# A change to a kernel

A Trainium2 kernel in raw Bass. Each change is traced through the code before it is run; then its result is given, and at the end why.

## The inputs

From the reference program:

~~~python
kernel_name = 'mk_seq_preln_d1_jaxref_r8_f9bb3d'
_drawn_inputs = setup_inputs
def setup_inputs(seed: int=0):
    np.random.seed(seed)
    _w = jnp.asarray
    def _L0_attn_setup():
        import jax, jax.numpy as jnp
        import numpy as np
        B, T, D, W = (2, 1024, 256, 128)
        PAD = -1.0
        key = jax.random.key(seed)
        k1, k2, k3 = jax.random.split(key, 3)
        x = jax.random.normal(k1, (B, T, D), jnp.float32)
        w_attn = jax.random.normal(k2, (3 * D, D), jnp.float32) * 0.02
        w_o = jax.random.normal(k3, (D, D), jnp.float32) * 0.02
        return {'x': x, 'w_attn': w_attn, 'w_o': w_o}
    _L0_attn_in = _L0_attn_setup()
    def _L0_ffn_setup():
        import jax, jax.numpy as jnp
        import numpy as np
        EPS = 1e-08
        def _quantize(w):
            gamma = jnp.mean(jnp.abs(w))
            return jnp.clip(jnp.round(w / (gamma + EPS)), -1.0, 1.0)
        def _bitlinear(x, w):
            return jnp.matmul(x, _quantize(w).T)
        key = jax.random.key(seed)
        k1, k2, k3, k4 = jax.random.split(key, 4)
        d, h = (256, 704)
        x = jax.random.normal(k1, (4, 256, d), dtype=jnp.float32)
        w1 = jax.random.normal(k2, (h, d), dtype=jnp.float32)
        w2 = jax.random.normal(k3, (h, d), dtype=jnp.float32)
        w3 = jax.random.normal(k4, (d, h), dtype=jnp.float32)
        return {'x': x, 'w1': w1, 'w2': w2, 'w3': w3}
    _L0_ffn_in = _L0_ffn_setup()
    _d = {'L0_attn_x': _L0_attn_in['x'], 'L0_attn_w_attn': _L0_attn_in['w_attn'], 'L0_attn_w_o': _L0_attn_in['w_o'], 'L0_ffn_w1': _L0_ffn_in['w1'], 'L0_ffn_w2': _L0_ffn_in['w2'], 'L0_ffn_w3': _L0_ffn_in['w3']}
    _x0 = _d['L0_attn_x']
    _d['L0_attn_x'] = jax.random.normal(jax.random.fold_in(jax.random.key(seed), 1), (8, 512, 256), dtype=_x0.dtype)
    del _x0
    return _d
def setup_inputs(seed=0):
    import zlib
    import numpy as np
    out = dict(_drawn_inputs(seed))
    spreads = {}
    factors = {'L0_attn_w_attn': 8.0, 'L0_attn_w_o': 8.0}
    for name, (base, spread) in spreads.items():
        noise = np.random.default_rng([zlib.crc32(name.encode()), seed]).standard_normal(out[name].shape)
        drawn = base * np.exp(spread * noise) if base else spread * noise
        out[name] = jnp.asarray(drawn.astype(out[name].dtype))
    for name, factor in factors.items():
        out[name] = (out[name] * factor).astype(out[name].dtype)
    return out
~~~

## The kernel

This version passes the check below. Parts that the changes do not touch are left out, as marked.

~~~python
from contextlib import ExitStack
import concourse.bass as bass
from concourse import mybir
P = 128
F32 = mybir.dt.float32
F32R = mybir.dt.float32r
BF16 = mybir.dt.bfloat16
ALU = mybir.AluOpType
ACT = mybir.ActivationFunctionType
AX_X = mybir.AxisListType.X
LN_EPS = 1e-5
QUANT_EPS = 1e-8
BIG = 3.4028234663852886e38
ZT, UV, SC, YA, XT, X2T = range(6)
A_USES = 12
FIRST_TURNS = {(0, XT): 0, (0, ZT): 2, (0, UV): 4, (1, XT): 6, (0, SC): 8, (1, ZT): 10, (0, YA): 12, (1, UV): 14,
               (0, X2T): 16}
FIRST_HIGHS = {(0, XT): 0, (0, ZT): 2, (0, UV): 4, (1, XT): 6, (1, ZT): 8, (1, UV): 10, (0, X2T): 12}
def turn_of(b, stage, last):
    if isinstance(b, int) and (b, stage) in FIRST_TURNS:
        return FIRST_TURNS[b, stage]
    if stage == XT:
        return b * A_USES - 2
    if stage == X2T:
        return b * A_USES + (10 if isinstance(b, int) and b == last else 12)
    return b * A_USES + 2 + 2 * stage
def highs_of(b, stage, last):
    if isinstance(b, int) and (b, stage) in FIRST_HIGHS:
# ... lines 29 to 34 left out
def build(nc, x, w_attn, w_o, w1, w2, w3, out):
    B, T, D = x.shape
    H = w1.shape[0]
    NB = T // P
    KD = D // P
    HC = H // P
    TAIL = H - HC * P
    assert NB == 4 and KD == 2 and TAIL == 64 and T == 512
    XB = NB * D
    NCH = 2 * HC + 1
    NU = HC + 1
    PS = 2
    WINDOW = float(P)
    x_dram = x.rearrange("b (j p) d -> p b j d", p=P)
    out_dram = out.rearrange("b (j p) d -> p b j d", p=P)
    with ExitStack() as ctx:
        def sb(name, shape, dt=F32):
            return ctx.enter_context(nc.sbuf_tensor(name, shape, dt))
        def bank(name):
            return ctx.enter_context(nc.psum_tensor(name, [P, 512], F32))
        def sem(name):
            return ctx.enter_context(nc.semaphore(name))
# ... lines 57 to 60 left out
        w12_n = sb("w12_n", [P, NCH, D])
# ... lines 62 to 64 left out
        above12, below12 = sb("above12", [P, NCH, D], BF16), sb("below12", [P, NCH, D], BF16)
# ... lines 66 to 71 left out
        thr, nthr = sb("thr", [P, 4]), sb("nthr", [P, 4])
        ident = sb("ident", [P, P])
        ident_bf, nident_bf = sb("ident_bf", [P, P], BF16), sb("nident_bf", [P, P], BF16)
        ones = sb("ones", [P, P])
        neg_half = sb("neg_half", [P, NB])
        cap01 = sb("cap01", [P, 2, 2, P])
        cap23 = sb("cap23", [P, 3, P])
        stats1, stats2 = sb("stats1", [P, NB, 6]), sb("stats2", [P, NB, 6])
        mv1, mv2 = sb("mv1", [P, NB, 2]), sb("mv2", [P, NB, 2])
        veps1, veps2 = sb("veps1", [P, NB]), sb("veps2", [P, NB])
        rstd1, rstd2 = sb("rstd1", [P, NB]), sb("rstd2", [P, NB])
        xn1, xn2 = sb("xn1", [P, NB, D]), sb("xn2", [P, NB, D])
# ... lines 84 to 92 left out
        hid_hi, hid_lo = sb("hid_hi", [P, HC, T], F32R), sb("hid_lo", [P, HC, T], F32R)
        tail_hi = sb("tail_hi", [TAIL, T], F32R)
        tail_st = sb("tail_st", [P, T], F32R)
        a_bank = [bank("a_bank0"), bank("a_bank1")]
        up_bank = [[bank(f"up{r}_{g}") for g in range(2)] for r in range(2)]
        d_bank = [bank("d_bank0"), bank("d_bank1")]
        prep_bank = [up_bank[0][0], up_bank[0][1], up_bank[1][0], up_bank[1][1]]
        x_loaded = sem("x_loaded")
        wat_loaded, wo_loaded, wv_loaded = sem("wat_loaded"), sem("wo_loaded"), sem("wv_loaded")
        w1_loaded, w2_loaded, w3_loaded = sem("w1_loaded"), sem("w2_loaded"), sem("w3_loaded")
        zeroed, consts_ready, caps_ready = sem("zeroed"), sem("consts_ready"), sem("caps_ready")
        comp_full = sem("comp_full")
        comp_hi, comp_done = sem("comp_hi"), sem("comp_done")
        wo_turned = sem("wo_turned")
        part_zeroed, part_ready = sem("part_zeroed"), sem("part_ready")
        total_ready, thr_ready = sem("total_ready"), sem("thr_ready")
        ternary_ready, below3_ready = sem("ternary_ready"), sem("below3_ready")
        tails_ready = sem("tails_ready")
        prep_full, prep_drained = sem("prep_full"), sem("prep_drained")
        stats1_done, mv1_ready, veps1_ready, rstd1_ready, xn1_ready = (
            sem("stats1_done"), sem("mv1_ready"), sem("veps1_ready"), sem("rstd1_ready"), sem("xn1_ready"))
        stats2_done, mv2_ready, veps2_ready, rstd2_ready, xn2_ready = (
            sem("stats2_done"), sem("mv2_ready"), sem("veps2_ready"), sem("rstd2_ready"), sem("xn2_ready"))
# ... lines 116 to 122 left out
        d_full, out_ready = sem("d_full"), sem("out_ready")
        stored = sem("stored")
        waits_alone = sem("waits_alone")
        block = ctx.enter_context(nc.Block())
        def wait_alone(eng, what, count):
            eng.wait_ge(what, count)
            eng.sem_inc(waits_alone, 1)
        nb12 = KD * NCH
        FILLS12 = [(0, 4), (NCH + 1, NCH + HC)] + [(4, 8), (8, 12)] + [(NCH + HC, NCH + HC + 4), (NCH + HC + 4, nb12)]
        N_FILLS = len(FILLS12) + KD * (HC + 1) // 4
        def fill_range(n):
            lo = 4 * (n - len(FILLS12))
            return FILLS12[n] if n < len(FILLS12) else (lo, lo + 4)
        def prep_bank_of(n):
            return prep_bank[n % 4] if n < len(FILLS12) else d_bank[(n - len(FILLS12)) % 2]
        def ternary_blocks(n):
            lo, hi = fill_range(n)
            if n < len(FILLS12):
                return [(above12[:, c, k * P:(k + 1) * P], below12[:, c, k * P:(k + 1) * P])
                        for k, c in (divmod(i, NCH) for i in range(lo, hi))]
            return [(above3[:, k, c * P:(c + 1) * P], below3[:, k, c * P:(c + 1) * P])
                    for c, k in (divmod(i, KD) for i in range(lo, hi))]
        def bank_of(b, stage, h):
            if isinstance(b, int) and (b, stage) == (1, XT):
                return prep_bank[2 + h]
            if isinstance(b, int) and (b, stage) == (0, X2T):
                return d_bank[h]
            return a_bank[h]
        def xT_of(b):
            return (x2T_hi, x2T_lo) if isinstance(b, int) and b == 0 else (xT_hi, xT_lo)
        def low_of(n):
            if n < HC:
                return hid_lo[:, n, :], hid[:, n % 2, :], hid_hi[:, n, :]
            return tail_st[0:TAIL, :], hid[0:TAIL, n % 2, :], tail_hi[0:TAIL, :]
        def xblk(b, j, n=1):
            return xs[:, bass.ds(b * XB + j * D, n * D)]
        @block.sync
        def _(sp):
            sp.dma_start(xblk(0, 0, NB).rearrange("p (j d) -> p j d", j=NB), x_dram[:, 0]).then_inc(x_loaded, 16)
            sp.wait_ge(x_loaded, 16)
            sp.dma_start(w12_n[:, 0:HC, :], w1[0:HC * P, :].rearrange("(c p) d -> p c d", p=P)).then_inc(w1_loaded, 16)
            sp.dma_start(w12_n[TAIL:P, 2 * HC, :], w1[HC * P:H, :]).then_inc(w1_loaded, 16)
            sp.dma_start(xblk(1, 0, NB).rearrange("p (j d) -> p j d", j=NB), x_dram[:, 1]).then_inc(x_loaded, 16)
            sp.dma_start(w12_n[:, HC:2 * HC, :], w2[0:HC * P, :].rearrange("(c p) d -> p c d", p=P)).then_inc(w2_loaded, 16)
            sp.dma_start(w12_n[0:TAIL, 2 * HC, :], w2[HC * P:H, :]).then_inc(w2_loaded, 16)
            sp.dma_start(w3_n[:, :, :], w3.rearrange("(c p) h -> p c h", p=P)).then_inc(w3_loaded, 16)
            with sp.Fori(2, B) as i:
                sp.wait_ge(x_loaded, 16 * i)
                dst = xs[:, bass.ds(i * XB, XB)].rearrange("p (j d) -> p j d", j=NB)
                src = x_dram[:, bass.ds(i, 1)].rearrange("p o j d -> p (o j) d")
                sp.dma_start(dst, src).then_inc(x_loaded, 16)
            with sp.Fori(0, B) as i:
                sp.wait_ge(out_ready, 2 * i + 2)
                dst = out_dram[:, bass.ds(i, 1)].rearrange("p o j d -> p (o j) d")
                src = xs[:, bass.ds(i * XB, XB)].rearrange("p (j d) -> p j d", j=NB)
                sp.dma_start(dst, src).then_inc(stored, 16)
            sp.wait_ge(stored, 16 * B)
        @block.tensor
        def _(pe):
            def a_take(b, stage, h, need=None):
                if isinstance(b, int) and (b, stage) in ((1, XT), (0, X2T)):
                    return bank_of(b, stage, h)
                if isinstance(b, int) and (b, stage) == (0, SC):
                    drained = turn_of(b, UV, B - 1) + h + 1
                    pe.wait_ge(a_drained, drained)
                    return a_bank[h]
                drained = turn_of(b, stage, B - 1) + h - 1
                if need is not None:
                    b0 = b if isinstance(b, int) else 3
                    if turn_of(b0, need, B - 1) + 2 > turn_of(b0, stage, B - 1) + h - 1:
                        drained = turn_of(b, need, B - 1) + 2
                if not (isinstance(drained, int) and drained <= 0):
                    pe.wait_ge(a_drained, drained)
                return a_bank[h]
            def turn(b, stage, xn, xn_ready):
                for k in range(KD):
                    bk = a_take(b, stage, k)
                    for j in range(NB):
                        if k == 0:
                            pe.wait_ge(xn_ready, b * NB + j + 1)
                        last = pe.transpose(bk[:, j * P:(j + 1) * P], xn[:, j, k * P:(k + 1) * P], ident[:, :])
                    last.then_inc(a_full, 1)
            def three(out_ap, terms):
                n = len(terms) * 3
                at = 0
                for lh, ll, rh, rl in terms:
                    for l, r in ((lh, rh), (lh, rl), (ll, rh)):
                        last = pe.matmul(out_ap, l, r, start=(at == 0), stop=(at == n - 1))
                        at += 1
                return last
            def z_products(b):
                x_hi, x_lo = xT_of(b)
                for m in range(KD):
                    bk = a_take(b, ZT, m, need=XT)
                    ms = slice(m * P, (m + 1) * P)
                    three(bk[:, :], [(m_hi[:, k, ms], m_lo[:, k, ms], x_hi[:, k, :], x_lo[:, k, :])
                                     for k in range(KD)]).then_inc(a_full, 1)
            def u_products(b):
                x_hi, x_lo = xT_of(b)
                for h in range(2):
                    bk = a_take(b, UV, h)
                    for j in (2 * h, 2 * h + 1):
                        js = slice(j * P, (j + 1) * P)
                        last = three(bk[:, (j % 2) * D:(j % 2 + 1) * D],
                                     [(x_hi[:, k, js], x_lo[:, k, js], wvo_hi[:, k, :], wvo_lo[:, k, :])
                                      for k in range(KD)])
                    last.then_inc(a_full, 1)
# ... lines 230 to 239 left out
            AT = {(0, 0): (0, 0), (0, 1): (0, P), (1, 1): (0, 2 * P), (1, 2): (0, 3 * P),
# ... lines 241 to 247 left out
                        for j in ([i - 1] if i else []) + [i]:
                            g, c = AT[(j, i)]
                            terms.append((at_hi[:, g, c:c + P], at_lo[:, g, c:c + P], u_hi[:, j, :], u_lo[:, j, :]))
                        last = three(bk[:, (i % 2) * D:(i % 2 + 1) * D], terms)
                    last.then_inc(a_full, 1)
            def up(b, n):
                if n == 0:
                    pe.wait_ge(a_drained, turn_of(b, X2T, B - 1) + 2)
                if not (isinstance(b, int) and b == 0 and n < 2):
                    pe.wait_ge(hid_ready, b * NU + n - 1)
                chunks = [n, HC + n] if n < HC else [2 * HC]
                for g, c in enumerate(chunks):
                    at = 0
# ... lines 261 to 265 left out
                last.then_inc(up_full, 1)
            def down(b, n, tokens=range(NB)):
                if isinstance(b, int) and b == B - 1 and n >= NU - 2:
                    pe.wait_ge(hid_lo_last, n - (NU - 2) + 1)
                else:
                    pe.wait_ge(hid_lo_ready, b * NU + n + 1)
                if n == HC:
                    pe.wait_ge(hid_hi_ready, b * (NU + 1) + NU + 1)
                for j in tokens:
                    if n == 0 and j % 2 == 0 and not (isinstance(b, int) and b == 0):
                        pe.wait_ge(out_ready, b * 2 + j // 2 - 1)
                    js = slice(j * P, (j + 1) * P)
                    parts = [hid_hi[:, n, js], hid_lo[:, n, js]] if n < HC else [tail_st[:, js]]
                    for q, part in enumerate(parts):
                        last = pe.matmul(d_bank[j // 2][:, (j % 2) * D:(j % 2 + 1) * D], part, w3T[:, n, :],
                                         start=(n == 0 and j % 2 == 0 and q == 0), stop=(n == NU - 1 and q == len(parts) - 1),
                                         skip_group_check=True)
                    if n == NU - 1 and j % 2 == 1:
                        last.then_inc(d_full, 1)
            def turn_ternary(ns):
                for n in ns:
                    if n >= 4:
                        pe.wait_ge(prep_drained, n - 3 if n < len(FILLS12) + 2 else n - 1)
                    for q, (hi, lo) in enumerate(ternary_blocks(n)):
                        o = prep_bank_of(n)[:, q * P:(q + 1) * P]
                        pe.matmul(o, hi, ident_bf[:, :], start=True, stop=False)
                        last = pe.matmul(o, lo, nident_bf[:, :], start=False, stop=True)
                    last.then_inc(prep_full, 1)
            def compose(bk, lhs, rhs):
                for k in range(KD):
                    for c in range(KD):
                        last = pe.matmul(bk[:, k * D:(k + 1) * D], lhs(c)[:, k * P:(k + 1) * P], rhs(c),
                                         start=(c == 0), stop=(c == KD - 1))
                last.then_inc(comp_full, 1)
            def abs_sum(w):
                c0, c1 = w * PS, (w + 1) * PS
                pe.wait_ge(part_ready, c1)
                pe.matmul(d_bank[1][:, c0:c1], ones[:, :], abs_part[:, c0:c1], start=True, stop=True).then_inc(comp_full, 1)
            pe.wait_ge(zeroed, 3)
            for _ in range(20):
                pe.matmul(prep_bank[0][:, 0:P], ones[:, :], ones[:, :], start=True, stop=True)
            pe.wait_ge(wat_loaded, 16)
            compose(d_bank[0], lambda c: wat[:, c, :], lambda c: wat[:, KD + c, :])
            pe.wait_ge(consts_ready, 1)
            pe.wait_ge(wo_loaded, 16)
            for e in range(KD):
                for c in range(KD):
# ... lines 313 to 322 left out
            pe.wait_ge(comp_done, 2)
            u_products(0)
            turn(1, XT, xn1, xn1_ready)
            abs_sum(1)
            scores(0)
            z_products(1)
            attend(0)
            abs_sum(2)
            u_products(1)
            pe.wait_ge(consts_ready, 3)
            pe.wait_ge(ternary_ready, 2)
            turn_ternary((0, 1))
            pe.wait_ge(ternary_ready, 4)
            turn_ternary((2,))
            pe.wait_ge(total_ready, 3)
            turn(0, X2T, xn2, xn2_ready)
            pe.wait_ge(tails_ready, 2)
            turn_ternary(range(3, len(FILLS12)))
            pe.wait_ge(prep_drained, len(FILLS12))
            def step(a, f, ahead, begun=False):
                if not begun:
                    z_products(a)
                up(f, 0)
                if not begun:
                    u_products(a)
                if begun:
                    pe.wait_ge(ternary_ready, 6)
                    pe.wait_ge(below3_ready, 2)
                    turn_ternary((len(FILLS12), len(FILLS12) + 1))
                up(f, 1)
                if begun:
                    turn_ternary((len(FILLS12) + 2,))
                up(f, 2)
                scores(a)
                up(f, 3)
                up(f, 4)
                attend(a)
                if begun:
                    pe.wait_ge(prep_drained, N_FILLS)
                down(f, 0)
                up(f, 5)
                if ahead:
                    turn(a + 1, XT, xn1, xn1_ready)
                down(f, 1)
                down(f, 2)
                down(f, 3)
                turn(a, X2T, xn2, xn2_ready)
                down(f, 4)
                down(f, 5)
            step(1, 0, True, begun=True)
            with pe.Fori(2, B - 1) as i:
                step(i, i - 1, True)
            step(B - 1, B - 2, False)
            last = B - 1
# ... lines 377 to 387 left out
        def _(act):
            def high_pair(b, stage, dst, halves=range(2)):
                for h in halves:
                    act.wait_ge(a_full, turn_of(b, stage, B - 1) + h + 1)
                    act.activation(dst(h), bank_of(b, stage, h)[:, :], ACT.Copy).then_inc(a_hi, 1)
            def x_high(b):
                high_pair(b, XT, lambda k: xT_of(b)[0][:, k, :])
            def z_high(b):
                high_pair(b, ZT, lambda m: z_hi[:, m, :])
            def u_high(b, halves=range(2)):
                high_pair(b, UV, lambda h: u_hi[:, 2 * h:2 * h + 2, :].rearrange("p j d -> p (j d)"), halves)
            def x2_high(b):
                high_pair(b, X2T, lambda k: x2T_hi[:, k, :])
            def squares(b, h):
                cols = slice(0, 512) if h == 0 else slice(P, 512)
                act.wait_ge(a_drained, turn_of(b, SC, B - 1) + h + 1)
                if not (isinstance(b, int) and b == 0):
                    act.wait_ge(at_lo_ready, b * 2 + h - 1)
                act.activation(sc_sq[:, h, cols], sc_pos[:, h, cols], ACT.Square, scale=1.0 / WINDOW).then_inc(sq_ready, 1)
                act.activation(at_hi[:, h, cols], sc_pos[:, h, cols], ACT.Square, scale=1.0 / WINDOW).then_inc(at_hi_ready, 1)
# ... lines 408 to 416 left out
            def hid_high(b, n):
                act.wait_ge(hid_ready, b * NU + n + 1)
                if n < HC:
                    act.activation(hid_hi[:, n, :], hid[:, n % 2, :], ACT.Copy).then_inc(hid_hi_ready, 1)
                else:
                    act.activation(tail_hi[0:TAIL, :], hid[0:TAIL, n % 2, :], ACT.Copy).then_inc(hid_hi_ready, 1)
            def tail_stack(b):
                act.activation(tail_st[TAIL:P, :], hid[0:TAIL, HC % 2, :], ACT.Copy).then_inc(hid_hi_ready, 1)
            def drain_ternary(ns):
                for n in ns:
                    act.wait_ge(prep_full, n + 1)
                    lo, hi = fill_range(n)
                    dst = w12T[:, :, :, :].rearrange("p k c q -> p (k c q)") if n < len(FILLS12) else \
                        w3T[:, :, :].rearrange("p c d -> p (c d)")
                    act.activation(dst[:, lo * P:hi * P], prep_bank_of(n)[:, 0:(hi - lo) * P], ACT.Copy)\
                       .then_inc(prep_drained, 1)
            def abs_sums(col, c, n, rows):
                act.activation(above12[rows, c:c + n, :].rearrange("p c d -> p (c d)"),
                               w12_n[rows, c:c + n, :].rearrange("p c d -> p (c d)"), ACT.Abs,
                               accum_out=abs_part[rows, col:col + 1]).then_inc(part_ready, 1)
            act.dma_start(wat[:, 0:2 * KD, :], w_attn[0:2 * D, :].rearrange("(c p) d -> p c d", p=P)).then_inc(wat_loaded, 16)
# ... lines 438 to 440 left out
            act.wait_ge(comp_full, 1)
            act.activation(m_hi[:, :, :].rearrange("p k d -> p (k d)"), d_bank[0][:, :], ACT.Copy).then_inc(comp_hi, 1)
            act.wait_ge(comp_full, 2)
            act.activation(woT[:, :, :].rearrange("p k d -> p (k d)"), d_bank[1][:, :], ACT.Copy).then_inc(wo_turned, 1)
            x_high(0)
            act.wait_ge(part_zeroed, 1)
            act.wait_ge(w1_loaded, 32)
            abs_sums(0, 0, HC, slice(0, P))
            act.wait_ge(comp_full, 3)
            act.activation(wvo_hi[:, :, :].rearrange("p k d -> p (k d)"), d_bank[0][:, :], ACT.Copy).then_inc(comp_hi, 1)
            abs_sums(1, 2 * HC, 1, slice(TAIL, P))
            z_high(0)
# ... lines 453 to 455 left out
            abs_sums(PS + 1, 2 * HC, 1, slice(0, TAIL))
            u_high(0, (1,))
            x_high(1)
            squares(0, 0)
            squares(0, 1)
            z_high(1)
            act.wait_ge(w3_loaded, 16)
            for k in range(KD):
                act.activation(above3[:, k, 0:H], w3_n[:, k, :], ACT.Abs, accum_out=abs_part[:, 2 * PS + k:2 * PS + k + 1])\
                   .then_inc(part_ready, 1)
            u_high(1)
            drain_ternary((0, 1))
            x2_high(0)
            drain_ternary(range(2, len(FILLS12)))
            def step(a, f, ahead, begun=False):
                if not begun:
                    z_high(a)
                gates(f, 0)
                if not begun:
                    u_high(a, (0,))
                hid_high(f, 0)
                if not begun:
                    u_high(a, (1,))
                if begun:
                    drain_ternary((len(FILLS12), len(FILLS12) + 1))
                for n in (1, 2):
                    gates(f, n)
                    hid_high(f, n)
                    if begun and n == 1:
                        drain_ternary((len(FILLS12) + 2,))
                squares(a, 0)
                squares(a, 1)
                for n in (3, 4):
                    gates(f, n)
                    hid_high(f, n)
                gates(f, 5)
                if ahead:
                    x_high(a + 1)
                hid_high(f, 5)
                tail_stack(f)
                x2_high(a)
# ... lines 497 to 510 left out
        def _(dve):
            def block_stats(b, stats, stats_done, blocks=range(NB)):
                for j in blocks:
                    dve.bn_stats(stats[:, j, :], xblk(b, j)).then_inc(stats_done, 1)
            def moments(b, stats, stats_done, mv, mv_ready, blocks=range(NB)):
                wait_alone(dve, stats_done, b * NB + blocks[-1] + 1)
                for j in blocks:
                    dve.bn_aggr(mv[:, j, :], stats[:, j, :]).then_inc(mv_ready, 1)
            def normalise(b, mv, rstd, rstd_ready, xn, xn_ready, blocks=range(NB), pieces=1):
                dve.wait_ge(rstd_ready, b * pieces + blocks[0] * pieces // NB + 1)
                for j in blocks:
                    dve.tensor_scalar(xn[:, j, :], xblk(b, j), mv[:, j, 0:1], rstd[:, j:j + 1],
                                      ALU.subtract, ALU.mult).then_inc(xn_ready, 1)
            def low(b, stage, h, hi, dst):
                dve.wait_ge(a_hi, highs_of(b, stage, B - 1) + h + 1)
                dve.tensor_tensor(dst, bank_of(b, stage, h)[:, :], hi.bitcast(F32), ALU.subtract).then_inc(a_drained, 1)
            def x_low(b):
                for k in range(KD):
                    low(b, XT, k, xT_of(b)[0][:, k, :], xT_of(b)[1][:, k, :])
            def z_low(b, chunks=range(KD)):
                for m in chunks:
                    low(b, ZT, m, z_hi[:, m, :], z_lo[:, m, :])
            def u_low(b, halves=range(2)):
                for h in halves:
                    hs = slice(2 * h, 2 * h + 2)
                    low(b, UV, h, u_hi[:, hs, :].rearrange("p j d -> p (j d)"),
                        u_lo[:, hs, :].rearrange("p j d -> p (j d)"))
            def x2_low(b):
                for k in range(KD):
                    low(b, X2T, k, x2T_hi[:, k, :], x2T_lo[:, k, :])
            def mask(b, h):
                dve.wait_ge(a_full, turn_of(b, SC, B - 1) + h + 1)
                if not (isinstance(b, int) and b == 0):
                    dve.wait_ge(at_hi_ready, b * 2 + h - 1)
                cap = cap01[:, :, :, :].rearrange("p a c q -> p (a c q)") if h == 0 else \
                    cap23[:, :, :].rearrange("p a q -> p (a q)")
                cols = slice(0, 512) if h == 0 else slice(P, 512)
                dve.scalar_tensor_tensor(out=sc_pos[:, h, cols], in0=a_bank[h][:, cols], scalar=0.0, in1=cap,
                                         op0=ALU.max, op1=ALU.min).then_inc(a_drained, 1)
            def add_attention(b):
                for h in range(2):
                    dve.wait_ge(a_full, turn_of(b, YA, B - 1) + h + 1)
                    dve.tensor_tensor(xblk(b, 2 * h, 2), a_bank[h][:, :], xblk(b, 2 * h, 2), ALU.add).then_inc(a_drained, 1)
                    if h == 1:
                        moments(b, stats2, stats2_done, mv2, mv2_ready, (0, 1))
                    wait_alone(dve, a_drained, turn_of(b, YA, B - 1) + h + 1)
                    block_stats(b, stats2, stats2_done, (2 * h, 2 * h + 1))
                moments(b, stats2, stats2_done, mv2, mv2_ready, (2, 3))
            def hidden(b, n):
                dve.wait_ge(gate_ready, b * NU + n + 1)
                if not (isinstance(b, int) and b == 0 and n < 2):
                    dve.wait_ge(hid_lo_ready, b * NU + n - 1)
                if n == HC % 2 and not (isinstance(b, int) and b == 0):
                    dve.wait_ge(hid_hi_ready, b * (NU + 1))
                rows = slice(0, P) if n < HC else slice(0, TAIL)
                dve.tensor_tensor(hid[rows, n % 2, :], up_bank[n % 2][1 if n < HC else 0][rows, :], gate[rows, n % 2, :],
                                  ALU.mult).then_inc(hid_ready, 1)
            def add_ffn(b):
                for h in range(2):
                    dve.wait_ge(d_full, b * 2 + h + 1)
                    dve.tensor_tensor(xblk(b, 2 * h, 2), d_bank[h][:, :], xblk(b, 2 * h, 2), ALU.add).then_inc(out_ready, 1)
            dve.memset(abs_part[:, :], 0.0).then_inc(part_zeroed, 1)
            dve.wait_ge(x_loaded, 16)
            block_stats(0, stats1, stats1_done)
            moments(0, stats1, stats1_done, mv1, mv1_ready)
            normalise(0, mv1, rstd1, rstd1_ready, xn1, xn1_ready)
            dve.wait_ge(comp_hi, 1)
            dve.tensor_tensor(m_lo[:, :, :].rearrange("p k d -> p (k d)"), d_bank[0][:, :],
                              m_hi[:, :, :].rearrange("p k d -> p (k d)").bitcast(F32), ALU.subtract).then_inc(comp_done, 1)
            x_low(0)
            dve.wait_ge(x_loaded, 32)
            block_stats(1, stats1, stats1_done)
            moments(1, stats1, stats1_done, mv1, mv1_ready)
            dve.wait_ge(comp_hi, 2)
            dve.tensor_tensor(wvo_lo[:, :, :].rearrange("p k d -> p (k d)"), d_bank[0][:, :],
                              wvo_hi[:, :, :].rearrange("p k d -> p (k d)").bitcast(F32), ALU.subtract).then_inc(comp_done, 1)
            def thresholds(w, tail_rows=None):
                dve.wait_ge(comp_full, 4 + w)
                dve.tensor_reduce(abs_total[:, w:w + 1], d_bank[1][:, w * PS:(w + 1) * PS], AX_X, ALU.add)\
                   .then_inc(total_ready, 1)
                dve.wait_ge(total_ready, w + 1)
                half_mean, half_eps = 0.5 / (H * D), 0.5 * QUANT_EPS
                for t, sign in ((thr, 1.0), (nthr, -1.0)):
                    for rows, c in [(slice(0, P), w)] + ([(tail_rows, 3)] if tail_rows else []):
                        dve.tensor_scalar(t[rows, c:c + 1], abs_total[rows, w:w + 1], sign * half_mean, sign * half_eps,
                                          ALU.mult, ALU.add).then_inc(thr_ready, 1)
            def compare(out, src, t, c, op):
                dve.tensor_scalar(out, src, t[:, c:c + 1], None, op).then_inc(ternary_ready, 1)
            z_low(0, (0,))
            thresholds(0, slice(TAIL, P))
            z_low(0, (1,))
            normalise(1, mv1, rstd1, rstd1_ready, xn1, xn1_ready)
            u_low(0, (0,))
            dve.wait_ge(thr_ready, 4)
            compare(above12[:, 0:HC, :], w12_n[:, 0:HC, :], thr, 0, ALU.is_gt)
            u_low(0, (1,))
            x_low(1)
            thresholds(1, slice(0, TAIL))
            compare(below12[:, 0:HC, :], w12_n[:, 0:HC, :], nthr, 0, ALU.is_lt)
            dve.wait_ge(caps_ready, 4)
            mask(0, 0)
            dve.wait_ge(thr_ready, 8)
            compare(above12[:, HC:2 * HC, :], w12_n[:, HC:2 * HC, :], thr, 1, ALU.is_gt)
            mask(0, 1)
            z_low(1, (0,))
            compare(below12[:, HC:2 * HC, :], w12_n[:, HC:2 * HC, :], nthr, 1, ALU.is_lt)
            z_low(1, (1,))
            add_attention(0)
            thresholds(2)
            normalise(0, mv2, rstd2, rstd2_ready, xn2, xn2_ready, (0, 1), 2)
            normalise(0, mv2, rstd2, rstd2_ready, xn2, xn2_ready, (2, 3), 2)
            u_low(1)
            x2_low(0)
            dve.wait_ge(thr_ready, 10)
            compare(above3[:, :, 0:H], w3_n[:, :, :], thr, 2, ALU.is_gt)
            compare(above3[:, :, H:H3], w3_n[:, :, HC * P:H], thr, 2, ALU.is_gt)
            def step(a, f, ahead, begun=False):
                if not begun:
                    z_low(a)
                hidden(f, 0)
                if ahead:
                    wait_alone(dve, x_loaded, 16 * a + 32)
                    block_stats(a + 1, stats1, stats1_done)
                    moments(a + 1, stats1, stats1_done, mv1, mv1_ready)
                if not begun:
                    u_low(a)
                hidden(f, 1)
                if ahead:
                    normalise(a + 1, mv1, rstd1, rstd1_ready, xn1, xn1_ready)
                hidden(f, 2)
                mask(a, 0)
                mask(a, 1)
                hidden(f, 3)
                hidden(f, 4)
                add_attention(a)
                normalise(a, mv2, rstd2, rstd2_ready, xn2, xn2_ready, (0, 1), 2)
                hidden(f, 5)
                normalise(a, mv2, rstd2, rstd2_ready, xn2, xn2_ready, (2, 3), 2)
                if ahead:
                    x_low(a + 1)
                x2_low(a)
                add_ffn(f)
            step(1, 0, True, begun=True)
            with dve.Fori(2, B - 1) as i:
# ... lines 655 to 660 left out
                dve.wait_ge(hid_hi_ready, last * (NU + 1) + n + 1)
                o, i, h = low_of(n)
                dve.tensor_tensor(o, i, h.bitcast(F32), ALU.subtract).then_inc(hid_lo_last, 1)
            add_ffn(last)
        @block.gpsimd
        def _(pool):
            def inv_std(n, mv, mv_ready, veps, veps_ready, rstd, rstd_ready, pieces, piece):
                js = slice(piece * NB // pieces, (piece + 1) * NB // pieces)
                wait_alone(pool, mv_ready, n * (NB // pieces) + NB // pieces)
                pool.tensor_scalar(veps[:, js], mv[:, js, 1], LN_EPS, None, ALU.add).then_inc(veps_ready, 1)
                pool.wait_ge(veps_ready, n + 1)
                pool.tensor_tensor(rstd[:, js], veps[:, js], neg_half[:, js], ALU.pow).then_inc(rstd_ready, 1)
            def inv_std1(b):
                inv_std(b, mv1, mv1_ready, veps1, veps1_ready, rstd1, rstd1_ready, 1, 0)
            def inv_std2(b):
                for piece in range(2):
                    inv_std(b * 2 + piece, mv2, mv2_ready, veps2, veps2_ready, rstd2, rstd2_ready, 2, piece)
            def hid_low(b, n):
                pool.wait_ge(hid_hi_ready, b * (NU + 1) + n + 1)
                o, i, h = low_of(n)
                pool.tensor_tensor(o, i, h.bitcast(F32), ALU.subtract).then_inc(hid_lo_ready, 1)
            def at_low(b):
                for h in range(2):
# ... lines 684 to 688 left out
            pool.memset(ident[:, :], 0.0).then_inc(zeroed, 1)
            pool.memset(neg_half[:, :], -0.5).then_inc(zeroed, 1)
            pool.memset(ones[:, :], 1.0).then_inc(zeroed, 1)
            pool.wait_ge(zeroed, 3)
            pool.affine_select(out=ident[:, :], in_=ident[:, :], compare_op=ALU.not_equal, fill=1.0, base=0,
                               pattern=[[-1, P]], channel_multiplier=1).then_inc(consts_ready, 1)
            inv_std1(0)
            pool.memset(cap01[:, :, :, :], BIG).then_inc(zeroed, 1)
            pool.memset(cap23[:, :, :], BIG).then_inc(zeroed, 1)
            pool.wait_ge(zeroed, 5)
            same = dict(compare_op=ALU.is_ge, fill=0.0, base=0, channel_multiplier=-1)
            before = dict(compare_op=ALU.is_ge, fill=0.0, base=0, channel_multiplier=1)
            pool.affine_select(out=cap01[:, :, 0, :], in_=cap01[:, :, 0, :], pattern=[[0, 2], [1, P]], **same).then_inc(caps_ready, 1)
            pool.affine_select(out=cap01[:, :, 1, :], in_=cap01[:, :, 1, :], pattern=[[0, 2], [-1, P]], **before).then_inc(caps_ready, 1)
            pool.affine_select(out=cap23[:, 0:2, :], in_=cap23[:, 0:2, :], pattern=[[0, 2], [1, P]], **same).then_inc(caps_ready, 1)
            pool.affine_select(out=cap23[:, 2, :], in_=cap23[:, 2, :], pattern=[[-1, P]], **before).then_inc(caps_ready, 1)
            pool.wait_ge(consts_ready, 1)
            pool.tensor_copy(ident_bf[:, :], ident[:, :]).then_inc(consts_ready, 1)
            pool.tensor_scalar(nident_bf[:, :], ident[:, :], -1.0, None, ALU.mult).then_inc(consts_ready, 1)
            inv_std1(1)
            at_low(0)
            pool.wait_ge(thr_ready, 8)
            for t, out, op in ((thr, above12, ALU.is_gt), (nthr, below12, ALU.is_lt)):
                pool.tensor_scalar(out[:, 2 * HC, :], w12_n[:, 2 * HC, :], t[:, 3:4], None, op).then_inc(tails_ready, 1)
            inv_std2(0)
            pool.wait_ge(w3_loaded, 16)
# ... lines 715 to 718 left out
            def step(a, f, ahead):
                hid_low(f, 0)
                if ahead:
                    inv_std1(a + 1)
                hid_low(f, 1)
                hid_low(f, 2)
                at_low(a)
                hid_low(f, 3)
                hid_low(f, 4)
                inv_std2(a)
                hid_low(f, 5)
# ... lines 730 to 735 left out
_INS = ['L0_attn_x', 'L0_attn_w_attn', 'L0_attn_w_o', 'L0_ffn_w1', 'L0_ffn_w2', 'L0_ffn_w3']
def kernel(**inputs):
# ... lines 738 to 743 left out
    for name in _INS:
        a = _np.ascontiguousarray(inputs[name])
        arrays[f"in_{name}_dram"] = a
        args.append(nc.dram_tensor(f"in_{name}_dram", a.shape, _mybir.dt.from_np(a.dtype), kind="ExternalInput").ap())
    shape = inputs['L0_attn_x'].shape
    args.append(nc.dram_tensor("out_0_dram", shape, _mybir.dt.float32, kind="ExternalOutput").ap())
# ... lines 750 to 753 left out
~~~

## The check

Each version is built for the chip and then run in the instruction-level simulator with its race detector on. The run must end, and the outputs must be finite and agree with the reference within bounds. A version can fail by a data race, a semaphore race, a deadlock, NaN or inf, wrong values, a read of memory that it has not written, or a refusal by the build. The simulator fills memory that was never written with NaN and refuses most reads of bytes that still belong to an earlier tile.

## Change 1, to the kernel above

~~~diff
--- before.py
+++ after.py
@@ -96,8 +96,7 @@
         a_bank = [bank("a_bank0"), bank("a_bank1")]
         up_bank = [[bank(f"up{r}_{g}") for g in range(2)] for r in range(2)]
         d_bank = [bank("d_bank0"), bank("d_bank1")]
-        prep_bank = [up_bank[0][0], up_bank[0][1], up_bank[1][0], up_bank[1][1]]
-        x_loaded = sem("x_loaded")
+        x0_half_loaded, x_loaded = sem("x0_half_loaded"), sem("x_loaded")
         wat_loaded, wo_loaded, wv_loaded = sem("wat_loaded"), sem("wo_loaded"), sem("wv_loaded")
         w1_loaded, w2_loaded, w3_loaded = sem("w1_loaded"), sem("w2_loaded"), sem("w3_loaded")
         zeroed, consts_ready, caps_ready = sem("zeroed"), sem("consts_ready"), sem("caps_ready")
@@ -130,11 +129,11 @@
         nb12 = KD * NCH
         FILLS12 = [(0, 4), (NCH + 1, NCH + HC)] + [(4, 8), (8, 12)] + [(NCH + HC, NCH + HC + 4), (NCH + HC + 4, nb12)]
         N_FILLS = len(FILLS12) + KD * (HC + 1) // 4
+        FILL_BANKS = [up_bank[0][0], up_bank[0][1], up_bank[1][0], up_bank[1][1], up_bank[0][0], up_bank[1][0],
+                      d_bank[0], d_bank[1], d_bank[0]]
         def fill_range(n):
             lo = 4 * (n - len(FILLS12))
             return FILLS12[n] if n < len(FILLS12) else (lo, lo + 4)
-        def prep_bank_of(n):
-            return prep_bank[n % 4] if n < len(FILLS12) else d_bank[(n - len(FILLS12)) % 2]
         def ternary_blocks(n):
             lo, hi = fill_range(n)
             if n < len(FILLS12):
@@ -144,7 +143,7 @@
                     for c, k in (divmod(i, KD) for i in range(lo, hi))]
         def bank_of(b, stage, h):
             if isinstance(b, int) and (b, stage) == (1, XT):
-                return prep_bank[2 + h]
+                return up_bank[1][h]
             if isinstance(b, int) and (b, stage) == (0, X2T):
                 return d_bank[h]
             return a_bank[h]
@@ -158,7 +157,9 @@
             return xs[:, bass.ds(b * XB + j * D, n * D)]
         @block.sync
         def _(sp):
-            sp.dma_start(xblk(0, 0, NB).rearrange("p (j d) -> p j d", j=NB), x_dram[:, 0]).then_inc(x_loaded, 16)
+            for h, loaded in enumerate((x0_half_loaded, x_loaded)):
+                sp.dma_start(xblk(0, 2 * h, 2).rearrange("p (j d) -> p j d", j=2), x_dram[:, 0, 2 * h:2 * h + 2])\
+                  .then_inc(loaded, 16)
             sp.wait_ge(x_loaded, 16)
             sp.dma_start(w12_n[:, 0:HC, :], w1[0:HC * P, :].rearrange("(c p) d -> p c d", p=P)).then_inc(w1_loaded, 16)
             sp.dma_start(w12_n[TAIL:P, 2 * HC, :], w1[HC * P:H, :]).then_inc(w1_loaded, 16)
@@ -171,12 +172,16 @@
                 dst = xs[:, bass.ds(i * XB, XB)].rearrange("p (j d) -> p j d", j=NB)
                 src = x_dram[:, bass.ds(i, 1)].rearrange("p o j d -> p (o j) d")
                 sp.dma_start(dst, src).then_inc(x_loaded, 16)
-            with sp.Fori(0, B) as i:
+            with sp.Fori(0, B - 1) as i:
                 sp.wait_ge(out_ready, 2 * i + 2)
                 dst = out_dram[:, bass.ds(i, 1)].rearrange("p o j d -> p (o j) d")
                 src = xs[:, bass.ds(i * XB, XB)].rearrange("p (j d) -> p j d", j=NB)
                 sp.dma_start(dst, src).then_inc(stored, 16)
-            sp.wait_ge(stored, 16 * B)
+            for h in range(2):
+                sp.wait_ge(out_ready, 2 * B - 1 + h)
+                sp.dma_start(out_dram[:, B - 1, 2 * h:2 * h + 2], xblk(B - 1, 2 * h, 2).rearrange("p (j d) -> p j d", j=2))\
+                  .then_inc(stored, 16)
+            sp.wait_ge(stored, 16 * (B + 1))
         @block.tensor
         def _(pe):
             def a_take(b, stage, h, need=None):
@@ -194,8 +199,8 @@
                 if not (isinstance(drained, int) and drained <= 0):
                     pe.wait_ge(a_drained, drained)
                 return a_bank[h]
-            def turn(b, stage, xn, xn_ready):
-                for k in range(KD):
+            def turn(b, stage, xn, xn_ready, chunks=range(KD)):
+                for k in chunks:
                     bk = a_take(b, stage, k)
                     for j in range(NB):
                         if k == 0:
@@ -251,6 +256,8 @@
                         last = three(bk[:, (i % 2) * D:(i % 2 + 1) * D], terms)
                     last.then_inc(a_full, 1)
             def up(b, n):
+                if isinstance(b, int) and b == 0 and n in (0, 1):
+                    pe.wait_ge(prep_drained, len(FILLS12) - (n == 0))
                 if n == 0:
                     pe.wait_ge(a_drained, turn_of(b, X2T, B - 1) + 2)
                 if not (isinstance(b, int) and b == 0 and n < 2):
@@ -284,10 +291,11 @@
                         last.then_inc(d_full, 1)
             def turn_ternary(ns):
                 for n in ns:
-                    if n >= 4:
-                        pe.wait_ge(prep_drained, n - 3 if n < len(FILLS12) + 2 else n - 1)
+                    before = [m for m in range(n) if FILL_BANKS[m] is FILL_BANKS[n]]
+                    if before:
+                        pe.wait_ge(prep_drained, before[-1] + 1)
                     for q, (hi, lo) in enumerate(ternary_blocks(n)):
-                        o = prep_bank_of(n)[:, q * P:(q + 1) * P]
+                        o = FILL_BANKS[n][:, q * P:(q + 1) * P]
                         pe.matmul(o, hi, ident_bf[:, :], start=True, stop=False)
                         last = pe.matmul(o, lo, nident_bf[:, :], start=False, stop=True)
                     last.then_inc(prep_full, 1)
@@ -302,8 +310,8 @@
                 pe.wait_ge(part_ready, c1)
                 pe.matmul(d_bank[1][:, c0:c1], ones[:, :], abs_part[:, c0:c1], start=True, stop=True).then_inc(comp_full, 1)
             pe.wait_ge(zeroed, 3)
-            for _ in range(20):
-                pe.matmul(prep_bank[0][:, 0:P], ones[:, :], ones[:, :], start=True, stop=True)
+            for _ in range(10):
+                pe.matmul(up_bank[0][0][:, 0:P], ones[:, :], ones[:, :], start=True, stop=True)
             pe.wait_ge(wat_loaded, 16)
             compose(d_bank[0], lambda c: wat[:, c, :], lambda c: wat[:, KD + c, :])
             pe.wait_ge(consts_ready, 1)
@@ -326,19 +334,18 @@
             abs_sum(1)
             scores(0)
             z_products(1)
+            pe.wait_ge(consts_ready, 3)
+            pe.wait_ge(ternary_ready, 2)
+            turn_ternary((0, 1))
             attend(0)
             abs_sum(2)
             u_products(1)
-            pe.wait_ge(consts_ready, 3)
-            pe.wait_ge(ternary_ready, 2)
-            turn_ternary((0, 1))
             pe.wait_ge(ternary_ready, 4)
             turn_ternary((2,))
             pe.wait_ge(total_ready, 3)
             turn(0, X2T, xn2, xn2_ready)
             pe.wait_ge(tails_ready, 2)
             turn_ternary(range(3, len(FILLS12)))
-            pe.wait_ge(prep_drained, len(FILLS12))
             def step(a, f, ahead, begun=False):
                 if not begun:
                     z_products(a)
@@ -366,8 +373,14 @@
                 down(f, 1)
                 down(f, 2)
                 down(f, 3)
-                turn(a, X2T, xn2, xn2_ready)
-                down(f, 4)
+                turn(a, X2T, xn2, xn2_ready, (0,))
+                if ahead:
+                    down(f, 4, (0, 1))
+                    turn(a, X2T, xn2, xn2_ready, (1,))
+                    down(f, 4, (2, 3))
+                else:
+                    turn(a, X2T, xn2, xn2_ready, (1,))
+                    down(f, 4)
                 down(f, 5)
             step(1, 0, True, begun=True)
             with pe.Fori(2, B - 1) as i:
@@ -428,7 +441,7 @@
                     lo, hi = fill_range(n)
                     dst = w12T[:, :, :, :].rearrange("p k c q -> p (k c q)") if n < len(FILLS12) else \
                         w3T[:, :, :].rearrange("p c d -> p (c d)")
-                    act.activation(dst[:, lo * P:hi * P], prep_bank_of(n)[:, 0:(hi - lo) * P], ACT.Copy)\
+                    act.activation(dst[:, lo * P:hi * P], FILL_BANKS[n][:, 0:(hi - lo) * P], ACT.Copy)\
                        .then_inc(prep_drained, 1)
             def abs_sums(col, c, n, rows):
                 act.activation(above12[rows, c:c + n, :].rearrange("p c d -> p (c d)"),
@@ -459,14 +472,15 @@
             squares(0, 0)
             squares(0, 1)
             z_high(1)
+            drain_ternary((0, 1))
             act.wait_ge(w3_loaded, 16)
             for k in range(KD):
                 act.activation(above3[:, k, 0:H], w3_n[:, k, :], ACT.Abs, accum_out=abs_part[:, 2 * PS + k:2 * PS + k + 1])\
                    .then_inc(part_ready, 1)
             u_high(1)
-            drain_ternary((0, 1))
+            drain_ternary((2,))
             x2_high(0)
-            drain_ternary(range(2, len(FILLS12)))
+            drain_ternary(range(3, len(FILLS12)))
             def step(a, f, ahead, begun=False):
                 if not begun:
                     z_high(a)
@@ -516,8 +530,8 @@
                 wait_alone(dve, stats_done, b * NB + blocks[-1] + 1)
                 for j in blocks:
                     dve.bn_aggr(mv[:, j, :], stats[:, j, :]).then_inc(mv_ready, 1)
-            def normalise(b, mv, rstd, rstd_ready, xn, xn_ready, blocks=range(NB), pieces=1):
-                dve.wait_ge(rstd_ready, b * pieces + blocks[0] * pieces // NB + 1)
+            def normalise(b, mv, rstd, rstd_ready, piece, xn, xn_ready, blocks=range(NB)):
+                dve.wait_ge(rstd_ready, piece)
                 for j in blocks:
                     dve.tensor_scalar(xn[:, j, :], xblk(b, j), mv[:, j, 0:1], rstd[:, j:j + 1],
                                       ALU.subtract, ALU.mult).then_inc(xn_ready, 1)
@@ -570,10 +584,12 @@
                     dve.wait_ge(d_full, b * 2 + h + 1)
                     dve.tensor_tensor(xblk(b, 2 * h, 2), d_bank[h][:, :], xblk(b, 2 * h, 2), ALU.add).then_inc(out_ready, 1)
             dve.memset(abs_part[:, :], 0.0).then_inc(part_zeroed, 1)
-            dve.wait_ge(x_loaded, 16)
-            block_stats(0, stats1, stats1_done)
-            moments(0, stats1, stats1_done, mv1, mv1_ready)
-            normalise(0, mv1, rstd1, rstd1_ready, xn1, xn1_ready)
+            for h, loaded in enumerate((x0_half_loaded, x_loaded)):
+                dve.wait_ge(loaded, 16)
+                block_stats(0, stats1, stats1_done, (2 * h, 2 * h + 1))
+                moments(0, stats1, stats1_done, mv1, mv1_ready, (2 * h, 2 * h + 1))
+            for h in range(2):
+                normalise(0, mv1, rstd1, rstd1_ready, h + 1, xn1, xn1_ready, (2 * h, 2 * h + 1))
             dve.wait_ge(comp_hi, 1)
             dve.tensor_tensor(m_lo[:, :, :].rearrange("p k d -> p (k d)"), d_bank[0][:, :],
                               m_hi[:, :, :].rearrange("p k d -> p (k d)").bitcast(F32), ALU.subtract).then_inc(comp_done, 1)
@@ -599,26 +615,26 @@
             z_low(0, (0,))
             thresholds(0, slice(TAIL, P))
             z_low(0, (1,))
-            normalise(1, mv1, rstd1, rstd1_ready, xn1, xn1_ready)
+            normalise(1, mv1, rstd1, rstd1_ready, 3, xn1, xn1_ready)
             u_low(0, (0,))
             dve.wait_ge(thr_ready, 4)
             compare(above12[:, 0:HC, :], w12_n[:, 0:HC, :], thr, 0, ALU.is_gt)
             u_low(0, (1,))
             x_low(1)
-            thresholds(1, slice(0, TAIL))
-            compare(below12[:, 0:HC, :], w12_n[:, 0:HC, :], nthr, 0, ALU.is_lt)
             dve.wait_ge(caps_ready, 4)
             mask(0, 0)
+            thresholds(1, slice(0, TAIL))
+            mask(0, 1)
+            compare(below12[:, 0:HC, :], w12_n[:, 0:HC, :], nthr, 0, ALU.is_lt)
+            z_low(1, (0,))
             dve.wait_ge(thr_ready, 8)
             compare(above12[:, HC:2 * HC, :], w12_n[:, HC:2 * HC, :], thr, 1, ALU.is_gt)
-            mask(0, 1)
-            z_low(1, (0,))
-            compare(below12[:, HC:2 * HC, :], w12_n[:, HC:2 * HC, :], nthr, 1, ALU.is_lt)
             z_low(1, (1,))
             add_attention(0)
+            compare(below12[:, HC:2 * HC, :], w12_n[:, HC:2 * HC, :], nthr, 1, ALU.is_lt)
             thresholds(2)
-            normalise(0, mv2, rstd2, rstd2_ready, xn2, xn2_ready, (0, 1), 2)
-            normalise(0, mv2, rstd2, rstd2_ready, xn2, xn2_ready, (2, 3), 2)
+            normalise(0, mv2, rstd2, rstd2_ready, 1, xn2, xn2_ready, (0, 1))
+            normalise(0, mv2, rstd2, rstd2_ready, 2, xn2, xn2_ready, (2, 3))
             u_low(1)
             x2_low(0)
             dve.wait_ge(thr_ready, 10)
@@ -636,16 +652,16 @@
                     u_low(a)
                 hidden(f, 1)
                 if ahead:
-                    normalise(a + 1, mv1, rstd1, rstd1_ready, xn1, xn1_ready)
+                    normalise(a + 1, mv1, rstd1, rstd1_ready, a + 3, xn1, xn1_ready)
                 hidden(f, 2)
                 mask(a, 0)
                 mask(a, 1)
                 hidden(f, 3)
                 hidden(f, 4)
                 add_attention(a)
-                normalise(a, mv2, rstd2, rstd2_ready, xn2, xn2_ready, (0, 1), 2)
+                normalise(a, mv2, rstd2, rstd2_ready, a * 2 + 1, xn2, xn2_ready, (0, 1))
                 hidden(f, 5)
-                normalise(a, mv2, rstd2, rstd2_ready, xn2, xn2_ready, (2, 3), 2)
+                normalise(a, mv2, rstd2, rstd2_ready, a * 2 + 2, xn2, xn2_ready, (2, 3))
                 if ahead:
                     x_low(a + 1)
                 x2_low(a)
@@ -664,17 +680,17 @@
             add_ffn(last)
         @block.gpsimd
         def _(pool):
-            def inv_std(n, mv, mv_ready, veps, veps_ready, rstd, rstd_ready, pieces, piece):
-                js = slice(piece * NB // pieces, (piece + 1) * NB // pieces)
-                wait_alone(pool, mv_ready, n * (NB // pieces) + NB // pieces)
-                pool.tensor_scalar(veps[:, js], mv[:, js, 1], LN_EPS, None, ALU.add).then_inc(veps_ready, 1)
-                pool.wait_ge(veps_ready, n + 1)
-                pool.tensor_tensor(rstd[:, js], veps[:, js], neg_half[:, js], ALU.pow).then_inc(rstd_ready, 1)
+            def inv_std(piece, mv, mv_ready, count, veps, veps_ready, rstd, rstd_ready, blocks=slice(0, NB)):
+                wait_alone(pool, mv_ready, count)
+                pool.tensor_scalar(veps[:, blocks], mv[:, blocks, 1], LN_EPS, None, ALU.add).then_inc(veps_ready, 1)
+                pool.wait_ge(veps_ready, piece + 1)
+                pool.tensor_tensor(rstd[:, blocks], veps[:, blocks], neg_half[:, blocks], ALU.pow).then_inc(rstd_ready, 1)
             def inv_std1(b):
-                inv_std(b, mv1, mv1_ready, veps1, veps1_ready, rstd1, rstd1_ready, 1, 0)
+                inv_std(b + 1, mv1, mv1_ready, (b + 1) * NB, veps1, veps1_ready, rstd1, rstd1_ready)
             def inv_std2(b):
-                for piece in range(2):
-                    inv_std(b * 2 + piece, mv2, mv2_ready, veps2, veps2_ready, rstd2, rstd2_ready, 2, piece)
+                for h in range(2):
+                    inv_std(b * 2 + h, mv2, mv2_ready, b * NB + 2 * h + 2, veps2, veps2_ready, rstd2, rstd2_ready,
+                            slice(2 * h, 2 * h + 2))
             def hid_low(b, n):
                 pool.wait_ge(hid_hi_ready, b * (NU + 1) + n + 1)
                 o, i, h = low_of(n)
@@ -692,7 +708,8 @@
             pool.wait_ge(zeroed, 3)
             pool.affine_select(out=ident[:, :], in_=ident[:, :], compare_op=ALU.not_equal, fill=1.0, base=0,
                                pattern=[[-1, P]], channel_multiplier=1).then_inc(consts_ready, 1)
-            inv_std1(0)
+            for h in range(2):
+                inv_std(h, mv1, mv1_ready, 2 * h + 2, veps1, veps1_ready, rstd1, rstd1_ready, slice(2 * h, 2 * h + 2))
             pool.memset(cap01[:, :, :, :], BIG).then_inc(zeroed, 1)
             pool.memset(cap23[:, :, :], BIG).then_inc(zeroed, 1)
             pool.wait_ge(zeroed, 5)
~~~

### Trace

1. Hunks, in order.
- `prep_bank` goes; a new semaphore `x0_half_loaded` comes.
- `FILL_BANKS` has nine entries: up00, up01, up10, up11, up00, up10, d0, d1, d0. Fill 5 moves from up01 to up10.
- `bank_of(1, XT, h)` is `up_bank[1][h]`, the same banks as before.
- The SP queue loads sequence 0 in two halves and stores the last sequence in two halves.
- `turn` takes `chunks`.
- `up(0, 0)` and `up(0, 1)` gain waits on `prep_drained`; the wait before `step` goes.
- `turn_ternary` derives its wait from `before`.
- Warm-up matmuls drop to 10.
- PE fills 0 and 1 move before `attend(0)`.
- In `step`, the X2T turn is split around `down(f, 4)`.
- ACT drains are reordered.
- DVE: two-piece first statistics, new `rstd_ready` counts, reordered compares and masks.
- Pool: `inv_std` takes explicit counts.

2. Can a half of x be read before it lands? The halves signal different semaphores, each waited at 16, so neither can fill the other's count. The Trainium skill's DMA page says only the full 16 means that all data landed, and that two DMAs in flight on one semaphore can mislead. Here `x_loaded` takes only half 1 at first. SP waits for 16 before it issues sequence 1, DVE later waits 32, and the loop at i = 2 waits 32. `x_dram[:, 0, 2h:2h+2]` is [P, 2, D], the destination's shape. Closed by `dve.wait_ge(loaded, 16)`.

3. Stores. B = 8. The loop runs i = 0..6, with last wait `out_ready` ≥ 14. The halves then wait for 15 and 16. `add_ffn(7)` increments to 15 after half 0 and 16 after half 1. `stored` receives 7·16 + 32 = 144 = 16·9, the final wait. All stores are counted.

4. First statistics. DVE half 0: `stats1_done` 2, `mv1_ready` 2. Half 1: 4 and 4. Pool piece 0 waits `mv1_ready` 2, raises `veps1_ready` to 1 and `rstd1_ready` to 1; piece 1 uses 4, 2, 2. `normalise` waits 1 and then 2, and raises `xn1_ready` to 4 in all. Sequence 1: `inv_std(2, ..., 8)` gives 3 and DVE waits 3. Sequence 4, with a = 3: piece 5, count 20, `rstd1_ready` 6; DVE waits a + 3 = 6. Sequence 7, with a = 6: piece 8, count 32, value 9; DVE waits 9. Equal.

5. Can the next sequence overwrite `mv1` or `rstd1` too early? DVE passes `rstd1_ready` 2 before `bn_aggr` of sequence 1, so both Pool reads of mv are over. Pool writes rstd only after `mv1_ready` 8, whose increments follow `normalise(0)` on DVE's FIFO queue. Half 1's mv and veps columns are disjoint from half 0's. For `inv_std2`, b = 3, h = 1 waits 16 with piece 7 and rstd 8; DVE waits a·2 + 2 = 8. Closed.

6. Banks of fills 0 to 5. Fill 4 has before = [0], waiting 1. Fill 5 has before = [2], waiting 3. Fills 0 to 3 have no wait of this kind. Are up10 and up11 free of the (1, XT) reads at fills 2 and 3? The DVE order of `a_drained` is x0 2, z0 4, u0 6, x1 8, masks 10, z1 12, YA 14, u1 16, x2 18. `z_products(1)` waits 9 and 10, above 8, and `x_low(1)` itself follows ACT's `a_hi`. Both readers are finished.

7. Fill 6 and fill 7 now carry no `prep_drained` wait. Does `x2_low(0)` still read d0 or d1? In the begun step `up(0, 0)` first waits `a_drained` ≥ 16 + 2 = 18, which is the second `x2_low(0)`. Those subtractions follow the ACT copies. Fill 8 has before = [6] and waits 7. `down(0, 0)` still follows `prep_drained` 9. Closed by `pe.wait_ge(a_drained, turn_of(b, X2T, B - 1) + 2)`.

8. Is `prep_drained` 5 enough for `up(0, 0)`? Banks: up00 held fills 0 and 4, up01 held fill 1, so 5 frees both. Weights: HC = 5 and NCH = 11, so chunks 0 and 5 are block indices 0, 11, 5, 16. Fills are (0,4), (12,16), (4,8), (8,12), (16,20), (20,22): these lie in fills 0, 3, 2, 4. Five drains cover them. The remaining fill 5 writes blocks 20 and 21, disjoint from that read. `up(0, 1)` waits 6, covering fill 5's bank up10 and every block. Later `up` calls follow it on PE.

9. Ternary sources. The new DVE order still makes counts 1 = above, chunks 0 to 4; 2 = below, same; 3 = above, 5 to 9; 4 = below, same. Fills 0 and 1 use chunks 0 to 4 only, behind 2. Fill 2 uses 4 to 7, behind 4. The tails still wait `tails_ready` 2. Does the first below compare have its threshold? `thr_ready` 4 was waited earlier. The second above compare waits 8, after `thresholds(1)`, so ACT's scratch write of `above12` is over through part_ready 4 and `comp_full` 5.

10. Does the new order deadlock? PE after `z_products(1)` waits `ternary_ready` 2. DVE reaches it after `mask(0,0)`, `thresholds(1)` and `mask(0,1)`, needing `scores(0)` and `abs_sum(1)`, all earlier on PE. Pool's identity copies need nothing from this wait. ACT runs `z_high(1)` before draining 0 and 1, so `z_low(1)` is not blocked by the drain. `attend(0)` can then take its banks at 11 and 12. Next, ACT's w3 sums feed `abs_sum(2)`. `add_attention(0)` precedes the fourth compare; fill 2, ACT's drain 2 and `x2_high(0)` follow. `thresholds(2)` needs `abs_sum(2)`, which PE issues before its wait for 4. No cycle appears. `attend`, `scores` and `at_low` are partly left out, but the hunks leave them alone.

11. d1 conflict between the `abs_sum(2)` write and the DVE reduce of `thresholds(1)`? The PSUM page of the Trainium skill makes access by two engines to the same bank and quadrant at the same time an error. PE passed `a_drained` 10, from `mask(0,1)`, queued after that reduce. Before X2T reuses d1, `total_ready` 3 closes the last reduce.

12. Split turn. At a = 1, f = 0: chunk 0 waits `a_drained` 23 and all four xn2 counts; chunk 1 waits 24 and needs no new xn wait because chunk 0 preceded it on PE. Could `down(0, 4, (0, 1))` hold chunk 1 for ever? It waits `hid_lo_ready` 5. Pool does `hid_low(f, 4)` before `inv_std2(a)`, which the xn2 wait already required. A middle trip, a = 4, waits 59 and 60 in the same way. Tokens 0..3 are each accumulated once for n = 4, with start false. x2T is overwritten only after PE's earlier `up(f, 5)`. Closed.

13. The warm-up writes up00 before fill 0 on the same engine, and its values are unused; ten repeats alter no wait. `FILL_BANKS` compares stored objects by identity, and the list reuses those objects.

14. No fault found. The riskiest access is `up(0, 0)` starting before fill 5 drains; `pe.wait_ge(prep_drained, len(FILLS12) - (n == 0))` covers its banks and blocks. The remaining risk lies in the partly omitted routines. The forecast is a pass.

Verdict before the run: it passes the check (chance of passing: 90 in 100).

### Result

The version passed the check.

## Why change 1 passed

A near version failed with a data race:

~~~text
PsumBankConflict: PSUM bank conflict (core 0): PE WRITE(up0_1) and the earlier Activation READ(up0_1) both use PSUM bank 3, partitions 0-31, and nothing orders them: the earlier instruction is Activation instruction #36 and engine PE is only synchronized with Activation instructions through #35.
Prior Instruction I-1281 : ACT Activation wait:S[prep_full]>=6 out=[dt.float32r@w12T_set+2560:[[2816, 128], [1, 256]]] in=[dt.float32@up0_1_set:[[512, 128], [1, 256]], 0, 1, 0] func=ActivationFunctionType.Copy  update:S[prep_drained]++1
[cut]
~~~

From that version to this one (the hunks that bear on the fault; 5 others are left out):

~~~diff
--- before.py
+++ after.py
@@ -131,9 +130,9 @@
         FILLS12 = [(0, 4), (NCH + 1, NCH + HC)] + [(4, 8), (8, 12)] + [(NCH + HC, NCH + HC + 4), (NCH + HC + 4, nb12)]
         N_FILLS = len(FILLS12) + KD * (HC + 1) // 4
+        FILL_BANKS = [up_bank[0][0], up_bank[0][1], up_bank[1][0], up_bank[1][1], up_bank[0][0], up_bank[1][0],
+                      d_bank[0], d_bank[1], d_bank[0]]
         def fill_range(n):
             lo = 4 * (n - len(FILLS12))
             return FILLS12[n] if n < len(FILLS12) else (lo, lo + 4)
-        def prep_bank_of(n):
-            return prep_bank[n % 4] if n < len(FILLS12) else d_bank[(n - len(FILLS12)) % 2]
         def ternary_blocks(n):
             lo, hi = fill_range(n)
@@ -258,5 +257,5 @@
                     last.then_inc(a_full, 1)
             def up(b, n):
-                if isinstance(b, int) and b == 0 and n in (0, HC - 1):
+                if isinstance(b, int) and b == 0 and n in (0, 1):
                     pe.wait_ge(prep_drained, len(FILLS12) - (n == 0))
                 if n == 0:
@@ -293,8 +292,9 @@
             def turn_ternary(ns):
                 for n in ns:
-                    if n >= 4:
-                        pe.wait_ge(prep_drained, n - 3 if n < len(FILLS12) + 2 else n - 1)
+                    before = [m for m in range(n) if FILL_BANKS[m] is FILL_BANKS[n]]
+                    if before:
+                        pe.wait_ge(prep_drained, before[-1] + 1)
                     for q, (hi, lo) in enumerate(ternary_blocks(n)):
-                        o = prep_bank_of(n)[:, q * P:(q + 1) * P]
+                        o = FILL_BANKS[n][:, q * P:(q + 1) * P]
                         pe.matmul(o, hi, ident_bf[:, :], start=True, stop=False)
                         last = pe.matmul(o, lo, nident_bf[:, :], start=False, stop=True)
@@ -437,5 +442,5 @@
                     dst = w12T[:, :, :, :].rearrange("p k c q -> p (k c q)") if n < len(FILLS12) else \
                         w3T[:, :, :].rearrange("p c d -> p (c d)")
-                    act.activation(dst[:, lo * P:hi * P], prep_bank_of(n)[:, 0:(hi - lo) * P], ACT.Copy)\
+                    act.activation(dst[:, lo * P:hi * P], FILL_BANKS[n][:, 0:(hi - lo) * P], ACT.Copy)\
                        .then_inc(prep_drained, 1)
             def abs_sums(col, c, n, rows):
~~~

The easiest place to break is `up(0, 0)`, which may start after five drains while ACT still has fill 5 to drain. The near version used `prep_bank[n % 4]`, so fill 5 sat in `up_bank[0][1]`. The message shows it: an Activation with `wait:S[prep_full]>=6` reads `up0_1` and writes `w12T_set+2560`, which is block 20 at 128 columns each. PE was synchronized only through Activation #35 and the read is #36, which fits a wait of 5. The PE writer is cut; likely it is `up(0, 0)`, whose second product goes to `up_bank[0][1]` (`hidden` reads it there).

In this version entry 5 of `FILL_BANKS` is `up_bank[1][0]`. Fills 0 and 4 (up0_0) and fill 1 (up0_1) are drained at 5, so `len(FILLS12) - (n == 0)` suffices for n = 0. `up(0, 1)` is the first `up` call to use `up_bank[1]`, and the second wait moved from `HC - 1` to 1, so it waits for 6. Fill 5 itself waits for `before[-1] + 1` = 3, the drain of fill 2. The chunks `up(0, 0)` needs, blocks 0, 5, 11 and 16, lie in fills 0, 2, 3 and 4.

The rule comes from the message: one bank, two engines, nothing ordering them. The PSUM page adds that such an overlap on the chip raises `PSUM_COLLISION`.

The trace in hindsight. The forecast was right. Step 8 decided it: it set the drain count of 5 against both banks and blocks of `up(0, 0)`, and 6 against fill 5's bank; step 14 named the same access as the riskiest. Step 6 supplied fill 5's own wait of 3. Step 10's claim about `attend(0)` waiting at 11 and 12 rests on a partly omitted routine, and step 8's reading of `up` on lines partly left out. The pass settles, for the simulator, the deadlock question of step 10 and the d1 overlap of step 11. Nothing about the chip is settled; the kernel there is not run.

To carry over. When a wait is lowered so a consumer starts before the last drain, check that every bank the consumer writes, as well as every block it reads, is covered by the lower count, and that the full count stands before the first reuse of the last fill's bank.
